# A change to a kernel

A Trainium2 kernel in raw Bass. Each change is traced through the code before it is run; then its result is given, and at the end why.

## The inputs

From the reference program:

~~~python
kernel_name = 'mk_cond_seq_d2_seqx_r2_c563f6'
~~~

The reference program's inputs, by name, type and shape:

~~~text
x: float32 [8, 512, 512]
cond_2048: float32 [8, 1024]
mask_BxSx1_fk1: float32 [8, 512, 1]
mask_BxS_ff1: float32 [8, 512]
L0_cond_ln_w: float32 [512]
L0_cond_ln_b: float32 [512]
L0_cond_Wq: float32 [512, 512]
L0_cond_bq: float32 [512]
L0_cond_Wk: float32 [512, 512]
L0_cond_bk: float32 [512]
L0_cond_Wv: float32 [512, 512]
L0_cond_bv: float32 [512]
L0_cond_W_emb: float32 [1024, 1024]
L0_cond_b_emb: float32 [1024]
L0_cond_ln2_w: float32 [512]
L0_cond_ln2_b: float32 [512]
L0_cond_W_out: float32 [512, 512]
L0_cond_b_out: float32 [512]
L1_cond_norm_w: float32 [512]
L1_cond_norm_b: float32 [512]
L1_cond_q_w: float32 [512, 512]
L1_cond_q_b: float32 [512]
L1_cond_k_w: float32 [512, 512]
L1_cond_k_b: float32 [512]
L1_cond_v_w: float32 [512, 512]
L1_cond_v_b: float32 [512]
L1_cond_emb_w: float32 [1024, 1024]
L1_cond_emb_b: float32 [1024]
L1_cond_sb_norm_w: float32 [512]
L1_cond_sb_norm_b: float32 [512]
L1_cond_out_w: float32 [512, 512]
L1_cond_out_b: float32 [512]
~~~

## The kernel

This version passes the check below. Parts that the changes do not touch are left out, as marked.

~~~python
from contextlib import ExitStack
import concourse.bass as bass
from concourse import mybir
ALU = mybir.AluOpType
ACT = mybir.ActivationFunctionType
AX = mybir.AxisListType
F32 = mybir.dt.float32
FR = mybir.dt.float32r
B, T, D, TE = 8, 512, 512, 1024
NT = T // 128
NC = D // 128
EPS = 1e-5
NEG = 1000000.0
H0, H1 = 8, 16
NG = 4
RM, RX, RE = 96, 98, 100
ADD = (("dve",) * 4, ("pool",) * 4, ("pool", "dve", "pool", "dve"))
class Counter:
    def __init__(self, handle):
        self.h, self.n = handle, 0
    def add(self, k):
        self.n += k
        return (self, self.n)
class Queues:
    def __init__(self, nc, ctx):
        self.nc, self.ctx, self.sems = nc, ctx, {}
        self.q = {e: [] for e in ("pe", "act", "dve", "pool", "sp")}
        self.seen = {e: {} for e in self.q}
    def sem(self, name):
        if name not in self.sems:
            self.sems[name] = Counter(self.ctx.enter_context(self.nc.semaphore("s_" + name)))
        return self.sems[name]
    def put(self, eng, fn, waits=(), sig=None):
        need = []
        for w in flat(waits):
            if self.seen[eng].get(w[0], 0) < w[1]:
                self.seen[eng][w[0]] = w[1]
                need.append(w)
        s = self.sem(sig) if sig else None
        step = 16 if eng == "sp" else 1
        self.q[eng].append((fn, need, s, step))
        return s.add(step) if s else None
    def run(self, eng, e):
        for fn, need, s, step in self.q[eng]:
            for c, v in need:
                e.wait_ge(c.h, v)
            ins = fn(e)
            if s:
                ins.then_inc(s.h, step)
def flat(ws):
    for w in ws:
        if w is None:
            continue
        if isinstance(w, tuple):
            yield w
        else:
            yield from flat(w)
def raw32(ap):
    return ap.bitcast(F32) if ap.dtype == FR else ap
class Ring:
    def __init__(self, bufs, name=""):
        self.bufs, self.name = bufs, name
        self.free = [(i, []) for i in range(len(bufs))]
    def take(self):
        assert self.free, "taken again before its readers were queued"
        i, w = self.free.pop(0)
        return i, self.bufs[i], w
    def release(self, i, *ticks):
        self.free.append((i, list(ticks)))
class Stream:
    def __init__(self, ring, load, items):
        self.ring, self.load, self.items, self.ready = ring, load, items, []
        self.fill()
    def fill(self):
        while self.items and self.ring.free:
            j, raw, w = self.ring.take()
            rows, src = self.items.pop(0)
            self.ready.append((j, raw, self.load(f"l_{self.ring.name}{j}", raw[0:rows, :], src, w)))
    def get(self):
        return self.ready.pop(0)
    def done(self, j, *ticks):
        self.ring.release(j, *ticks)
        self.fill()
def interleave(*gens):
    live = [[g, (b - a) / total, a] for g, total, a, b in gens if g is not None]
    while live:
        it = min(live, key=lambda x: x[2])
        try:
            it[2] += next(it[0]) * it[1]
        except StopIteration:
            live.remove(it)
def chain(*gens):
    for g in gens:
        if g is not None:
            yield from g
def cond_two_layers(nc, A, out):
    ctx = ExitStack()
    with ctx:
        Q = Queues(nc, ctx)
        put = Q.put
        def sb(name, shape, dt=F32, c=ctx):
            return c.enter_context(nc.sbuf_tensor(name, shape, dt))
        md = nc.dram_tensor("mask_scratch", [2, B, T], F32, kind="Internal").ap()
        qkd = nc.dram_tensor("stack_scratch", [2, 2, 2, 128, T], F32, kind="Internal").ap()
        x1d = nc.dram_tensor("x1_scratch", [B, T, D], F32, kind="Internal").ap()
        Wh = {n: sb("Wh_" + n, [128, NC, D], FR) for n in "qkvo"}
        Wl = {n: sb("Wl_" + n, [128, NC, D], FR) for n in "qkvo"}
        xin = sb("xin", [128, NT, D])
        xTh = sb("xTh", [128, NC, T], FR)
        xTl = sb("xTl", [128, NC, T], FR)
        yb = sb("yb", [128, NT, D])
        sTh = sb("sTh", [128, NC, T], FR)
        sTl = sb("sTl", [128, NC, T], FR)
        tbr = Ring([sb("tb0", [128, D]), sb("tb1", [128, D])])
        vt = Ring([sb("vt0", [128, D]), sb("vt1", [128, D])])
        wr = Ring([sb(f"wr{i}", [128, D]) for i in range(4)], "w")
        bvB = sb("bvB", [128, D])
        boB = sb("boB", [128, D])
        ident = sb("ident", [128, 128])
        ones = sb("ones", [128, 32])
        mhalf = sb("mhalf", [128, NT])
        cols = sb("cols", [128, 24])
        bqc = sb("bqc", [128, NC])
        bkc = sb("bkc", [128, NC])
        mk = sb("mk", [128, B, NT])
        mod = sb("mod", [128, 2, NC, B])
        cT = sb("cT", [128, 8, B])
        cS = sb("cS", [128, 8, B])
        cU = sb("cU", [128, 8, B])
        st = sb("st", [128, 2, NT, 6])
        mv = sb("mv", [128, 2, NT, 2])
        ve = sb("ve", [128, 2, NT])
        rs = sb("rs", [128, 2, NT])
        nm = sb("nm", [128, 2, NT])
        c0 = ExitStack()
        mB = Ring([sb("mB0", [128, T], c=c0)])
        ET = sb("ET", [128, NC, T], c=c0)
        Eh = sb("Eh", [128, NT, D], FR, c=c0)
        El = sb("El", [128, NT, D], FR, c=c0)
        vh = sb("vh", [128, NT, D], FR, c=c0)
        vl = sb("vl", [128, NT, D], FR, c=c0)
        eq = sb("eq", [128, NT, D], c=c0)
        qh = Ring([sb("qh0", [128, T], FR, c=c0), sb("qh1", [128, T], FR, c=c0)])
        ql = Ring([sb("ql0", [128, T], FR, c=c0), sb("ql1", [128, T], FR, c=c0)])
        bqB = sb("bqB", [128, D], c=c0)
        Af = sb("Af", [128, NC, 64], c=c0)
        Ah = sb("Ah", [128, NC, 130], FR, c=c0)
        Al = sb("Al", [128, NC, 130], FR, c=c0)
        qmx = sb("qmx", [128, 2, H0], c=c0)
        kmx = sb("kmx", [128, 2, NC], c=c0)
        kmb = sb("kmb", [128, 2, NC], c=c0)
        knb = sb("knb", [128, 2, NC], c=c0)
        ksm = sb("ksm", [128, 2, NC], c=c0)
        krc = sb("krc", [128, 2, NC], c=c0)
        yrc = sb("yrc", [128, 4], c=c0)
        c0.close()
        c1 = ctx
        Qs = [sb(f"Qs{i}", [128, 4, T], FR, c=c1) for i in range(2)]
        Ks = [sb(f"Ks{i}", [128, 4, T], FR, c=c1) for i in range(2)]
        sg = {n: sb("sg_" + n, [128, 2, T], FR, c=c1) for n in "qk"}
        vf = sb("vf", [128, NT, D], c=c1)
        Pb = Ring([sb(f"Pb{i}", [128, 4, T], c=c1) for i in range(3)])
        rd = sb("rd", [128, NT, NG, 4], c=c1)
        sel = sb("sel", [128, 36], c=c1)
        nx = sb("nx", [128, 2, 16], c=c1)
        nxh = sb("nxh", [16, 128], FR, c=c1)
        nxl = sb("nxl", [16, 128], FR, c=c1)
        ps = [ctx.enter_context(nc.psum_tensor(f"ps{i}", [128, 512], F32)) for i in range(8)]
        work = Ring([ps[0], ps[1]])
        aux = Ring([ps[2], ps[3], ps[4]])
        aux2 = Ring([ps[5], ps[6], ps[7]])
        sbank = Ring([ps[2], ps[3]])
        tbank = Ring([ps[4], ps[5]])
        PV, DEN = ps[6], ps[7]
        t_c = put("pool", lambda e: e.memset(ones[:], 1.0), sig="ones")
        t_c0 = put("pool", lambda e: e.memset(ident[:], 0.0), sig="const")
        t_id = put("pool", lambda e: e.affine_select(out=ident[:], in_=ident[:], compare_op=ALU.not_equal,
                                                     fill=1.0, base=0, pattern=[[-1, 128]],
                                                     channel_multiplier=1), [t_c0], sig="const")
        t_mh = put("pool", lambda e: e.memset(mhalf[:], -0.5), sig="const")
        def load(name, dst, src, waits=()):
            dst, src = raw32(dst), raw32(src)
            return put("sp", lambda e: e.dma_start(dst, src), waits, sig=name)
        t_mk = load("l_mk", mk[:], A["mk"])
        t_cT = load("l_cT", cT[:], A["cT"])
        t = put("act", lambda e: e.activation(cS[:], cT[:], ACT.Tanh, scale=0.5), [t_cT], "c_tanh")
        t2 = put("dve", lambda e: e.tensor_scalar(cU[:], cT[:], 0.5, None, ALU.mult), [t_cT], "c_half")
        t_cS = put("dve", lambda e: e.scalar_tensor_tensor(out=cS[:], in0=cS[:], scalar=1.0, in1=cU[:],
                                                           op0=ALU.add, op1=ALU.mult), [t, t2], "c_silu")
        state = {"set": [], "mod": [], "lnb": [], "cols": [], "bv": [], "bo": [], "bq": [], "bk": [], "w": {},
                 "lnb_use": []}
        wfree = {n: [] for n in "qkvo"}
        yfree = {"yb": [], "sT": []}
        stored = {}
        def prep_cols(L):
            t = load(f"l_cols{L}", cols[:, 0:16], A[f"cols{L}"], [state["cols"]])
            i, lb, lw = vt.take()
            for c in range(NC):
                tl = put("dve", lambda e, c=c: e.tensor_scalar(lb[:, c * 128:(c + 1) * 128], ident[:], 0.0,
                                                               cols[:, 4 + c:5 + c], ALU.mult, ALU.add),
                         [t, t_id, lw], "lnb_b")
            state["cols_in"], state["lnb_in"] = t, tl
            state["lnb"] = [i, lb]
            state["cols"], state["lnb_use"] = [tl], []
        def prep_cols_end():
            vt.release(state["lnb"][0], *state["lnb_use"])
        def w_items(L, names):
            for n in names:
                for k in range(NC):
                    yield 128, A[f"W{n}{L}"][k * 128:(k + 1) * 128, :]
                if n == "k" or (n == "q" and L == 1):
                    yield 128, A[f"b{n}{L}"].partition_broadcast(128)
        def mod_items(L):
            for half in range(2):
                n = slice(half * 512, (half + 1) * 512)
                for k in range(8):
                    yield 128, A[f"We{L}"][k * 128:(k + 1) * 128, n]
                yield B, A[f"be{L}"][n].partition_broadcast(B)
        def prep_w(L, n, raws, bk=None):
            bk = bk or work
            fold = n != "o"
            i, bank, bw = bk.take() if fold else (None, None, [])
            row = bvB if n == "v" else bqB if n == "q" and L == 0 else boB if n == "o" else None
            if row is not None:
                trow = load(f"l_b{n}", row[:], A[f"b{n}{L}"].partition_broadcast(128), [state["b" + n]])
            for kt_ in range(NC):
                j, raw, tr = raws.get()
                sc = cols[:, kt_:kt_ + 1] if fold else 1.0
                hi, lo = Wh[n][:, kt_, :], Wl[n][:, kt_, :]
                th = put("act", lambda e, a=hi, r=raw, s=sc: e.activation(a, r[:], ACT.Identity, scale=s),
                         [tr, state["cols_in"], wfree[n]], f"w_hi")
                tl = put("dve", lambda e, a=lo, h=hi, r=raw, s=sc: e.scalar_tensor_tensor(
                    out=a, in0=r[:], scalar=s, in1=h.bitcast(F32), op0=ALU.mult, op1=ALU.subtract),
                    [tr, th, state["cols_in"], wfree[n]], "w_lo")
                if fold:
                    tm = put("pe", lambda e, k=kt_, r=raw, b_=bank, lb=state["lnb"][1]: e.matmul(
                        b_[:], lb[:, k * 128:(k + 1) * 128], r[:], start=(k == 0), stop=(k == NC - 1)),
                        [tr, state["lnb_in"], bw], "w_bias")
                    raws.done(j, th, tl, tm)
                else:
# ... lines 241 to 254 left out
            else:
# ... lines 256 to 260 left out
                for c in range(NC):
                    td = put("dve", lambda e, r=raw, c=c: e.tensor_tensor(
                        r[:, c * 128:(c + 1) * 128], r[:, c * 128:(c + 1) * 128], ident[:], ALU.mult),
                        [ta, t_id], "b_diag")
                tc = put("dve", lambda e, r=raw, k=col: e.tensor_reduce(
# ... lines 266 to 270 left out
        def prep_mod(L, raws, bk=None, halves=range(2)):
            bk = bk or work
            for half in halves:
                i, bank, bw = bk.take()
                for k in range(8):
                    j, raw, tr = raws.get()
                    tm = put("pe", lambda e, k=k, r=raw, b_=bank: e.matmul(
                        b_[0:B, :], cS[:, k, :], r[:], start=(k == 0), stop=(k == 7)), [tr, t_cS, bw], "e_mm")
                    raws.done(j, tm)
                    yield 0.9
# ... lines 281 to 291 left out
                if half == 0:
                    t1 = put("dve", lambda e, s=src: e.tensor_scalar(mod[:, 0], s, 1.0, 0.5, ALU.add, ALU.mult),
                             [tt, state["mod"]], "e_mod")
                    bk.release(i, t1)
                    state["mod_scale"] = t1
                else:
                    for c in range(NC):
                        t2 = put("dve", lambda e, c=c, s=src: e.tensor_scalar(
                            mod[:, 1, c, :], s[:, c, :], 0.5, None, ALU.mult), [tt, state["mod"]], "e_mod")
                    bk.release(i, t2)
                    for c in range(NC):
                        t3 = put("dve", lambda e, c=c: e.scalar_tensor_tensor(
                            out=mod[:, 1, c, :], in0=mod[:, 0, c, :], scalar=cols[:, 12 + c:13 + c],
                            in1=mod[:, 1, c, :], op0=ALU.mult, op1=ALU.add), [state["mod_scale"], t2, state["cols_in"]], "e_mod")
                    for c in range(NC):
                        t3 = put("dve", lambda e, c=c: e.tensor_scalar(
                            mod[:, 0, c, :], mod[:, 0, c, :], cols[:, 8 + c:9 + c], None, ALU.mult),
                            [t3, state["cols_in"]], "e_mod")
                    state["mod_in"], state["mod"] = t3, []
# ... lines 311 to 314 left out
        def norm(L, src, dst, tin, nm_, res):
# ... lines 316 to 321 left out
            tv = put("dve", lambda e: e.tensor_scalar(ve[:, p, :], mv[:, p, :, 1], EPS, None, ALU.add), [tg], "ln_ve")
            tn = put("dve", lambda e: e.tensor_scalar(nm[:, p, :], mv[:, p, :, 0], -1.0, None, ALU.mult), [tg], "ln_nm")
            tr = put("pool", lambda e: e.tensor_tensor(rs[:, p, :], ve[:, p, :], mhalf[:], ALU.pow), [tv, t_mh, state["set"]],
                     "ln_rs")
            tn = put("pool", lambda e: e.tensor_tensor(nm[:, p, :], nm[:, p, :], rs[:, p, :], ALU.mult), [tn, tr], "ln_nr")
            yield 0.2
            for t in range(NT):
                if L == 0:
                    res.append(put("pool", lambda e, t=t: e.tensor_scalar(
                        dst[:, t, :], src[:, t, :], rs[:, p, t:t + 1], nm[:, p, t:t + 1], ALU.mult, ALU.add),
                        [tn], nm_))
                else:
                    res.append(put("act", lambda e, t=t: e.activation(
                        dst[:, t, :], src[:, t, :], ACT.Identity, scale=rs[:, p, t:t + 1], bias=nm[:, p, t:t + 1]),
                        [tn], nm_))
                yield 0.3
            lnfree[p] = [res[-1]]
        def t4(x):
            return x[:, 0:512].rearrange("p (t n) -> p t n", t=NT)
        def turn(bank, srcs, waits, name):
            for t, s in enumerate(srcs):
                r = put("pe", lambda e, t=t, s=s: e.transpose(bank[:, t * 128:(t + 1) * 128], s, ident[:]),
                        [waits, t_id], name)
            return r
        def product(bank, lh, ll, rh, rl, waits, name, kw=None):
            for k in range(NC):
                def f(e, k=k):
                    e.matmul(bank[:], lh(k), rh(k), start=(k == 0), stop=False)
                    e.matmul(bank[:], lh(k), rl(k), start=False, stop=False)
                    return e.matmul(bank[:], ll(k), rh(k), start=False, stop=(k == NC - 1))
                r = put("pe", f, [waits, kw[k]] if kw else waits, name)
                yield r
        xs = {"free": [], "T": None}
        def xbuf(L, b):
            return xin if L == 0 or b % 2 == 0 else vf
        def load_x(L, b, waits):
            src = A["x"] if L == 0 else x1d
            xs["in", L, b] = load(f"l_x{b % 2}", xbuf(L, b)[:],
                                  src[b].rearrange("(t p) d -> p t d", p=128), waits)
        def norm_x(L, b):
            buf = xbuf(L, b)
            xs["n", L, b] = []
            yield from norm(L, buf, buf, [xs["in", L, b]] * NT, "xn", xs["n", L, b])
        def turn_x(L, b):
# ... lines 366 to 368 left out
            for c in range(NC):
# ... lines 370 to 375 left out
                bk.release(i, th, tl)
                xt.append([th, tl])
                yield 0.5
            xs["turned", L, b] = [tt]
            xs["T"] = xt
            if L == 0 and b + 1 < B:
                load_x(0, b + 1, [tt])
        def channel_major(n, g):
            return (lambda k: Wh[n][:, k, g * 128:(g + 1) * 128], lambda k: Wl[n][:, k, g * 128:(g + 1) * 128],
                    lambda k: xTh[:, k, :], lambda k: xTl[:, k, :])
        def token_major(n, t):
            return (lambda k: xTh[:, k, t * 128:(t + 1) * 128], lambda k: xTl[:, k, t * 128:(t + 1) * 128],
                    lambda k: Wh[n][:, k, :], lambda k: Wl[n][:, k, :])
        ys = {}
        def norm_y(L, b, ty):
            ys["n"] = []
            yield from norm(L, yb, yb, ty, "yn", ys["n"])
        def add_bo(t):
            j, xt, tx = ys["x", t]
            ys["x", t] = (j, xt, put("pool", lambda e: e.tensor_tensor(xt[:], xt[:], boB[:], ALU.add),
                                     [tx, state["bo_in"]], "xb"))
        def silu_y(L, b):
            bk = aux2 if L == 0 else work
            ys["T"] = []
            xsrc = A["x"] if L == 0 else x1d
            for t in range(NT):
                j, xt, xw = wr.take()
                ys["x", t] = (j, xt, load(f"l_w{j}", xt[:], xsrc[b, t * 128:(t + 1) * 128, :], xw))
            for c in range(NC):
                i, bank, bw = bk.take()
                tt = turn(bank, [yb[:, t, c * 128:(c + 1) * 128] for t in range(NT)], [ys["n"], bw], "yn_tr")
                j, th_, thw = tbr.take()
                ta = put("act", lambda e, c=c, b_=bank, o=th_: e.activation(
                    o[:], b_[:], ACT.Tanh, scale=mod[:, 0, c, b:b + 1], bias=mod[:, 1, c, b:b + 1]),
                    [tt, state["mod_in"], thw], "y_tanh")
                yield 0.3
                yv = yb[:, :, c * 128:(c + 1) * 128]
                tu = put("dve", lambda e, c=c, b_=bank, o=yv: e.tensor_scalar(
                    o, t4(b_), mod[:, 0, c, b:b + 1], mod[:, 1, c, b:b + 1], ALU.mult, ALU.add),
                    [tt, ta, state["mod_in"]], "y_u")
                bk.release(i, ta, tu)
                tsf = put("dve", lambda e, o=yv, h=th_: e.scalar_tensor_tensor(
                    out=o, in0=t4(h), scalar=1.0, in1=o, op0=ALU.add, op1=ALU.mult), [ta, tu], "y_s")
                tbr.release(j, tsf)
                yield 0.2
                tsh = put("act", lambda e, c=c, o=yv: e.copy(t4(sTh[:, c, :]), o),
                          [tsf, yfree["sT"]], "s_hi")
                yield 0.1
                tsl = put("dve" if L == 0 else "pool", lambda e, c=c, o=yv: e.tensor_tensor(
                    t4(sTl[:, c, :]), o, t4(sTh[:, c, :].bitcast(F32)), ALU.subtract),
                    [tsf, tsh, yfree["sT"]], "s_lo")
                ys["T"].append([tsh, tsl])
                yield 0.2
                if L == 1:
                    add_bo(c)
            yfree["yb"] = [tsh, tsl]
            state["mod"] = [ta, tu]
        def out_y(L, b, tiles):
            bk = aux2 if L == 0 else work
            for t in tiles:
                if L == 0:
                    add_bo(t)
                j, xt, tx = ys["x", t]
                i, bank, bw = bk.take()
                for tm in product(bank, lambda k, t=t: sTh[:, k, t * 128:(t + 1) * 128],
                                  lambda k, t=t: sTl[:, k, t * 128:(t + 1) * 128],
                                  lambda k: Wh["o"][:, k, :], lambda k: Wl["o"][:, k, :],
                                  [state["w"]["o"], bw], "o_mm", ys["T"]):
                    yield 0.65
                to = put("dve", lambda e, x=xt, b_=bank: e.tensor_tensor(x[:], b_[:], x[:], ALU.add), [tm, tx], "o_add")
                bk.release(i, to)
                dst = x1d if L == 0 else out
                tst = load(f"st{j}", dst[b, t * 128:(t + 1) * 128, :], xt[:], [to])
                wr.release(j, tst)
                stored.setdefault((L, b), []).append(tst)
            state["bo"] = [tx]
            yfree["sT"] = [tm]
            wfree["o"] = [tm]
# ... lines 454 to 459 left out
        def load_m0(b):
            im, mrow_, mw = mB.take()
            r0["m", b] = (im, mrow_, load("l_mB", mrow_[:], A["m0"][b].partition_broadcast(128), mw))
        def mask_m0(b):
            im, m, tm_ = r0["m", b]
            r0["m", b] = (im, m, put("dve", lambda e: e.tensor_scalar(m[:], m[:], 1.0, NEG, ALU.subtract, ALU.mult),
                                     [tm_], "mB"))
        def k0(b):
# ... lines 468 to 494 left out
        def v0(b):
            for t in range(NT):
# ... lines 497 to 507 left out
                tl = put("dve", lambda e, v=vb, t=t: e.scalar_tensor_tensor(
                    out=vl[:, t, :], in0=v[:], scalar=mk[:, b, t:t + 1], in1=vh[:, t, :].bitcast(F32),
                    op0=ALU.mult, op1=ALU.subtract), [ta, th, f0["v"]], "v_lo")
                vt.release(j, th, tl)
            wfree["v"] = [tm]
            state["bv"] = [ta]
            r0["v", b] = [th, tl]
        def q0(b):
            for t in range(NT):
# ... lines 517 to 524 left out
                tx = put("dve", lambda e, v=v3, t=t: e.tensor_reduce(qmx[:, t % 2, :], v, AX.X, ALU.max),
                         [ta, f0["qs"][t % 2]], "q_max")
                tsb = put("pool", lambda e, v=v3, t=t: e.tensor_tensor(
                    v, v, qmx[:, t % 2, :].unsqueeze(2).to_broadcast([128, H0, 64]), ALU.subtract), [tx], "q_sub")
                f0["qs"][t % 2] = [tsb]
# ... lines 530 to 550 left out
        def state0(b):
# ... lines 552 to 554 left out
                def f(e, g=g, b_=bank):
                    n = slice(g * 128, (g + 1) * 128)
                    for t in range(NT):
                        e.matmul(b_[:, n], Eh[:, t, n], vh[:, t, n], start=(t == 0), stop=False)
                        e.matmul(b_[:, n], Eh[:, t, n], vl[:, t, n], start=False, stop=False)
                        r = e.matmul(b_[:, n], El[:, t, n], vh[:, t, n], start=False, stop=(t == NT - 1))
                    return r
# ... lines 562 to 566 left out
            for h in range(2):
                r_ = slice(64 * h, 64 * h + 64)
                tf = put("dve", lambda e, r_=r_, h=h, b3=b3: e.tensor_tensor(
                    Af[r_], b3[r_, :, 64 * h:64 * h + 64],
                    krc[r_, p, :].unsqueeze(2).to_broadcast([64, NC, 64]), ALU.mult),
                    [ta, r0["krc", b], f0["A"]], "A_sc")
                tz.append(tf)
                th2 = put("act", lambda e, r_=r_, h=h: e.copy(Ah[r_, :, 64 * h:64 * h + 64], Af[r_]),
                          [tf, f0["A"], t_as], "A_hi")
# ... lines 576 to 582 left out
        def y0(b):
            held = None
            for g in range(NC + 1):
# ... lines 586 to 598 left out
                if held is not None:
                    hg, jh, ah, jl, al, th, tl = held
                    for half in range(2):
                        i, bank, bw = aux2.take()
                        def f(e, half=half, g=hg, b_=bank, ah=ah, al=al):
                            for u in range(2):
                                t = 2 * half + u
                                n, o = slice(t * 128, (t + 1) * 128), b_[:, u * 130:(u + 1) * 130]
                                e.matmul(o, ah[:, n], Ah[:, g, :], start=True, stop=False)
                                e.matmul(o, ah[:, n], Al[:, g, :], start=False, stop=False)
                                r = e.matmul(o, al[:, n], Ah[:, g, :], start=False, stop=True)
                            return r
                        tm = put("pe", f, [th, tl, r0["A", b], bw], "y_mm")
                        y3 = bank[:, 0:260].rearrange("p (u n) -> p u n", u=2)
                        tr = put("dve", lambda e, y3=y3: e.reciprocal(
                            yrc[:].rearrange("p (u h) -> p u h", u=2), y3[:, :, 128:130]),
                            [tm, f0.get("yrc", [])], "y_rc")
                        o4 = yb[:, 2 * half:2 * half + 2, hg * 128:(hg + 1) * 128]
                        ty = put("dve", lambda e, o4=o4, y3=y3: e.tensor_tensor(
                            o4.rearrange("p u (h d) -> p u h d", h=2),
                            y3[:, :, 0:128].rearrange("p u (h d) -> p u h d", h=2),
                            yrc[:].rearrange("p (u h) -> p u h", u=2).unsqueeze(3).to_broadcast([128, 2, 2, 64]),
                            ALU.mult), [tr, yfree["yb"]], "y_sc")
                        aux2.release(i, ty)
                        f0["yrc"] = [ty]
                        yield 0.45
                    qh.release(jh, tm)
# ... lines 626 to 628 left out
            f0["A"] = [tm]
            r0["y", b] = [ty] * NT
        s1 = {"stack": {0: [], 1: []}, "qsg": [], "ksg": [], "v": [], "Ps": [], "yT": [], "dT": [], "nx": {0: [], 1: []},
              "mr": [], "rd": [], "nxd": [], "pv": [], "den": []}
        r1 = {}
        mf = {}
        def begin1(after):
            im, mt_, mw = vt.take()
            mrow, mrh, mrl = mt_[0:B, :], sg["q"][0:B, 0, :], sg["q"][0:B, 1, :]
            tm_ = load("l_mr", mrow, A["m1"], mw)
            t1 = put("dve", lambda e: e.tensor_scalar(mrow, mrow, 1.0, NEG, ALU.subtract, ALU.mult), [tm_], "mr")
            t2 = put("act", lambda e: e.copy(mrh, mrow), [t1, after], "mr_hi")
            t3 = put("dve", lambda e: e.tensor_tensor(mrl, mrow, mrh.bitcast(F32), ALU.subtract),
                     [t1, t2, after], "mr_lo")
            mf["m"] = [load("l_mrs0", md[0], mrh, [t2]), load("l_mrs1", md[1], mrl, [t3])]
            s1["qsg"] = mf["m"]
            vt.release(im, t2, t3)
            prev = t_sel
            for i in range(2):
                ta = put("pool", lambda e, i=i: e.memset(Qs[i][RM:RM + 32].bitcast(F32), 1.0), [after, prev], "st_set")
                tb_ = prev = put("pool", lambda e, i=i: e.memset(Ks[i][RM:RM + 32].bitcast(F32), 1.0),
                                 [after, ta], "st_set")
                s1["stack"][i] = [ta, tb_]
            state["set"] = [tb_]
            mf["after"] = after
        def v1(b, tiles=range(NT)):
            for t in tiles:
                i, bank, bw = work.take()
                for tm in product(bank, *token_major("v", t), [state["w"]["v"], bw], "v_mm", xs["T"]):
                    yield 0.65
                j, vb, vw = vt.take()
                ta = put("dve", lambda e, v=vb, b_=bank: e.tensor_tensor(v[:], b_[:], bvB[:], ALU.add),
                         [tm, state["bv_in"], vw], "v_add")
                work.release(i, ta)
                yield 0.2
                tv = put("act", lambda e, v=vb, t=t: e.activation(
                    xbuf(1, b)[:, t, :], v[:], ACT.Identity, scale=mk[:, b, t:t + 1]),
                    [ta, t_mk1, xs["turned", 1, b], mf["after"]], "v_out")
                vt.release(j, tv)
            wfree["v"] = [tm]
            r1["v", b] = [tv]
        def qk1(b, g):
            par = (4 * b + g) % 2
            for n in "qk":
                col = bqc if n == "q" else bkc
                i, bank, bw = work.take()
                for tm in product(bank, *channel_major(n, g), [state["w"][n], bw], n + "_mm", xs["T"]):
                    yield 0.65
                hi, lo = sg[n][:, 0, :], sg[n][:, 1, :]
                th = put("act", lambda e, a=hi, b_=bank, c=col: e.activation(
                    a, b_[:], ACT.Identity, bias=c[:, g:g + 1]),
                    [tm, s1[n + "sg"], mf["after"], state["b" + n + "_in"]], n + "_hi")
                yield 0.3
                tl = put("dve", lambda e, a=lo, h=hi, b_=bank, c=col: e.scalar_tensor_tensor(
                    out=a, in0=b_[:], scalar=c[:, g:g + 1], in1=h.bitcast(F32),
                    op0=ALU.add, op1=ALU.subtract), [tm, th, s1[n + "sg"], mf["after"]], n + "_lo")
                work.release(i, th, tl)
                ts = load(f"stq_{n}{par}", qkd[par, "qk".index(n)].rearrange("s p n -> p s n"), sg[n][:],
                          [th, tl, r1.get(("ld", n, par))])
                s1[n + "sg"] = [ts]
                r1[n, b, g] = ts
            if g == NG - 1:
                xs["free"] = [tm]
        def stack1(b, g):
            par = (4 * b + g) % 2
            free = [s1["stack"][par], mf["after"]]
            r1["stack", b, g] = []
            for n, S, rows in (("q", Qs[par], (0, 0, 1)), ("k", Ks[par], (0, 1, 0))):
                for r, p in enumerate(rows):
                    td = load(f"stk{n}{par}", S[32 * r:32 * r + 32, :, :],
                              qkd[par, "qk".index(n), p].rearrange("(j r) n -> r j n", r=32),
                              [r1[n, b, g], free])
                r1["ld", n, par] = [td]
                r1["stack", b, g].append(td)
            if g < 2:
                td = load(f"stm{par}", Ks[par][RM:RM + 2, :, :],
                          md[:, b, :].unsqueeze(1).to_broadcast([2, 4, T]), [mf["m"], free])
                r1["stack", b, g].append(td)
        def max1(b, g):
            par = (4 * b + g) % 2
            for j in range(4):
                for t in range(NT):
                    i, bank, bw = sbank.take()
                    tm = put("pe", lambda e, j=j, t=t, b_=bank: e.matmul(
                        b_[:], Qs[par][0:RX, j, t * 128:(t + 1) * 128], Ks[par][0:RX, j, :], start=True, stop=True),
                        [r1["stack", b, g], bw], "S")
                    tx = put("dve", lambda e, j=j, t=t, b_=bank: e.tensor_reduce(
                        nx[:, par, j * NT + t:j * NT + t + 1], b_[:], AX.X, ALU.max, negate=True),
                        [tm, s1["nx"][par], mf["after"]], "S_max")
                    sbank.release(i, tx)
                    yield 0.216
            yield 0.3
            i, bank, bw = sbank.take()
            tt = put("pe", lambda e, b_=bank: e.transpose(b_[0:16, 0:128], nx[:, par, :], ident[:]), [tx, bw], "nx_tr")
            th = put("act", lambda e, b_=bank: e.copy(nxh[:], b_[0:16, 0:128]), [tt, s1["nxd"]], "nx_hi")
            yield 0.1
            tl = put("dve", lambda e, b_=bank: e.tensor_tensor(
                nxl[:], b_[0:16, 0:128], nxh[:].bitcast(F32), ALU.subtract),
                [tt, th, s1["nxd"]], "nx_lo")
            sbank.release(i, th, tl)
            s1["nx"][par] = [tt]
            for r, src in ((RX, nxh), (RX + 1, nxl)):
                td = load(f"nxd{par}", Qs[par][r:r + 1, :, :].rearrange("p j (t n) -> p (j t) n", t=NT),
                          src[:], [th, tl, tm])
            s1["nxd"] = [td]
            r1["nx", b, g] = [td]
        def att1(b, g, after_st):
            par = (4 * b + g) % 2
            prev = None
            def pv(m, pb, te):
                def f(e, m=m, pb=pb):
                    for j in range(4):
                        h = 4 * g + j
                        r = e.matmul(PV[32 * j:32 * j + 32, :], xbuf(1, b)[:, m, h * 32:(h + 1) * 32], pb[:, j, :],
                                     start=(m == 0), stop=(m == NT - 1))
                    return r
                return put("pe", f, [te, r1["v", b], s1["pv"]], "PV")
            def add(j, m, acc, pb, pte, tk):
                eng = ADD[m - 1][j]
                return put(eng, lambda e: e.tensor_tensor(acc[:, j, :], acc[:, j, :], pb[:, j, :], ALU.add),
                           [pte[j], tk[j]], f"Ps_{eng}")
            tk = None
            for m in range(NT + 1):
                if m < NT:
                    ip, pb, pw = Pb.take()
                    te = []
                    for j in range(4):
                        i, bank, bw = tbank.take()
                        tm = put("pe", lambda e, j=j, m=m, b_=bank: e.matmul(
                            b_[:], Ks[par][0:RE, j, m * 128:(m + 1) * 128], Qs[par][0:RE, j, :], start=True, stop=True),
                            [r1["nx", b, g], bw], "ST")
                        te.append(put("act", lambda e, j=j, b_=bank, pb=pb: e.activation(
                            pb[:, j, :], b_[:], ACT.Exp), [tm, pw, mf["after"]], "P"))
                        tbank.release(i, te[-1])
                        yield 0.216
                        if m >= 2:
                            tk[j] = add(j, m - 1, pk, prev[2], prev[3], tk)
                    if m == NT - 1:
                        s1["stack"][par] = [tm]
                        if after_st is not None:
                            after_st()
                if prev is not None:
                    pm, pip, ppb, pte = prev
                    tpv = pv(pm, ppb, pte)
                    yield 1.1
                    if pm == 0:
                        ik, pk, tk = pip, ppb, [tpv] * 4
                    elif m < NT:
                        Pb.release(pip, tpv, *tk)
                if m < NT:
                    prev = (m, ip, pb, te)
            for j in range(4):
                tk[j] = add(j, NT - 1, pk, ppb, pte, tk)
            Pb.release(pip, tpv, *tk)
            iy, yT, yw = vt.take()
            tcy = put("act", lambda e: e.copy(yT[:], PV[:]), [tpv, yw], "yT")
            if g == NG - 1 and b + 2 < B:
                load_x(1, b + 2, [tpv, stored[0, b + 2]])
            r1["tail", b, g] = (iy, yT, tcy, tk, ik, pk)
        def tail1(b, g):
            iy, yT, tcy, tps, ik, pk = r1["tail", b, g]
            yield 0.2
            ta = turn(PV, [yT[:, t * 128:(t + 1) * 128] for t in range(NT)], [tcy], "y1_tr")
            vt.release(iy, ta)
            yield 0.1
            ty = put("act", lambda e: e.copy(yb[:, :, g * 128:(g + 1) * 128],
                                             PV[:].rearrange("p (t n) -> p t n", t=NT)), [ta, yfree["yb"]], "y1")
            s1["pv"] = [ty]
            yield 0.9
            def f(e):
                for j in range(4):
                    r = e.matmul(DEN[32 * j:32 * j + 32, :], sel[:, 4 - g:36 - g], pk[:, j, :],
                                 start=(g == 0), stop=(g == NG - 1))
                return r
            td = put("pe", f, [tps, s1["den"], t_sel], "den")
            Pb.release(ik, td)
            yield 1.1
            if g == NG - 1:
                idt, dT, dw = vt.take()
                tcd = put("act", lambda e: e.copy(dT[:], DEN[:]), [td, dw], "dT")
                yield 1.0
                tb_ = turn(DEN, [dT[:, t * 128:(t + 1) * 128] for t in range(NT)], [tcd], "d1_tr")
                vt.release(idt, tb_)
                tr = put("dve", lambda e: e.reciprocal(
                    rd[:].rearrange("p t g j -> p t j g"),
                    DEN[:].rearrange("p (t j l) -> p t j l", t=NT, j=4)[:, :, :, 0:4]),
                    [tb_, s1["rd"], mf["after"]], "rd")
                s1["den"] = [tr]
                ys_ = []
                for t in range(NT):
                    ys_.append(put("dve", lambda e, t=t: e.tensor_tensor(
                        yb[:, t, :].rearrange("p (h l) -> p h l", h=H1),
                        yb[:, t, :].rearrange("p (h l) -> p h l", h=H1),
                        rd[:, t, :, :].rearrange("p g j -> p (g j)").unsqueeze(2).to_broadcast([128, H1, 32]),
                        ALU.mult), [ty, tr], "y1_sc"))
                    yield 0.4
                s1["rd"] = [ys_[-1]]
                yield from norm_y(1, b, ys_)
        def run(*gs):
            for _ in chain(*gs):
                pass
        spare = Ring([ET[:, c, :] for c in range(NC)], "x")
        def begin_w1():
            load_x(1, 0, [stored[0, 0], xs["turned", 0, B - 1]])
            spare.free = [(i, f0["ET"]) for i, _ in spare.free]
            prep_cols(1)
            return Stream(spare, load, [*w_items(1, "qkv")])
        load_x(0, 0, [])
        load_m0(0)
        prep_cols(0)
        w0 = Stream(wr, load, [*w_items(0, "kvqo"), *mod_items(0)])
        interleave((chain(prep_w(0, "k", w0), turn_x(0, 0)), 8.2, 0, 1), (norm_x(0, 0), 3.0, 0, 0.3))
        mask_m0(0)
        for b in range(B):
            past, first = b >= 1, b == 0
            interleave((k0(b), 10.4, 0, 1), (y0(b - 1) if past else None, 6.8, 0.05, 1),
                       (norm_x(0, b + 1) if b + 1 < B else None, 3.0, 0.3, 0.9),
                       (chain(prep_w(0, "v", w0, aux2), prep_w(0, "q", w0, aux2)) if first else None, 10.0, 0.2, 1))
            if first:
                prep_cols_end()
            interleave((v0(b), 11.6, 0, 1), (turn_e0(b), 3.2, 0.1, 0.8),
                       (norm_y(0, b - 1, r0["y", b - 1]) if past else None, 3.0, 0, 0.8),
                       (prep_w(0, "o", w0, aux2) if first else None, 4.0, 0, 1))
            interleave((q0(b), 11.6, 0, 1), (state0(b), 2.6, 0.35, 1),
                       (silu_y(0, b - 1) if past else None, 3.2, 0, 0.75),
                       (prep_mod(0, w0, aux2) if first else None, 16.2, 0, 1))
            if b + 1 == B:
                w1 = begin_w1()
            interleave((out_y(0, b - 1, range(NT)) if past else None, 10.4, 0.05, 1),
                       (turn_x(0, b + 1), 3.2, 0, 0.9) if b + 1 < B else
                       (chain(prep_w(1, "q", w1), prep_w(1, "k", w1)), 10.0, 0, 0.9),
                       (norm_x(1, 0) if b + 1 == B else None, 3.0, 0.4, 1))
        t_mk1 = load("l_mk1", mk[:], A["mk1"], [r0["v", B - 1]])
        interleave((prep_w(1, "v", w1), 5.0, 0, 0.9), (y0(B - 1), 6.8, 0, 1))
        prep_cols_end()
        after = list(flat([[w for _, w in spare.free], f0["A"], f0["E"], f0["v"], f0["eq"], f0["ET"], f0["yrc"], f0["ks"][0], f0["ks"][1],
                           r0["krc", B - 1], f0["Aw"], state["bq"], state["bk"]]))
        t_sel = put("pool", lambda e: e.memset(sel[:], 0.0), after, "sel")
        t_sel = put("pool", lambda e: e.memset(sel[:, 4:5], 1.0), [t_sel], "sel")
        begin1(after)
        load_x(1, 1, [stored[0, 1], after])
        interleave((chain(turn_x(1, 0), qk1(0, 0)), 9.0, 0, 1),
                   (chain(norm_y(0, B - 1, r0["y", B - 1]), silu_y(0, B - 1)), 6.2, 0, 1))
        stack1(0, 0)
        interleave((chain(v1(0), qk1(0, 1)), 15.6, 0, 1), (out_y(0, B - 1, range(NT)), 10.4, 0.2, 1))
        stack1(0, 1)
        last_psum = [w for r in (aux, aux2) for _, w in r.free]
        for r in (sbank, tbank):
            r.free = [(i, last_psum) for i in range(2)]
        s1["pv"], s1["den"] = list(last_psum), list(last_psum)
        w1 = Stream(wr, load, [*w_items(1, "o"), *mod_items(1)])
        run(max1(0, 0))
        seq = [(b, g) for b in range(B) for g in range(NG)]
        for n, (b, g) in enumerate(seq):
            nx1 = seq[n + 1] if n + 1 < len(seq) else None
            nx2 = seq[n + 2] if n + 2 < len(seq) else None
            fill, cost = [], 0.1
            if nx2:
                fill.append(qk1(*nx2))
                cost += 5.8
            if b == 0 and g < 3:
                fill += [prep_w(1, "o", w1) if g == 0 else prep_mod(1, w1, None, [g - 1])]
                cost += 4.0 if g == 0 else 8.1
            if g == 0 and b >= 1:
                fill += [silu_y(1, b - 1)]
                cost += 3.8
            if g == 1 and b + 1 < B:
                fill += [turn_x(1, b + 1)]
                cost += 3.2
            if g in (1, 2) and b >= 1:
                fill += [out_y(1, b - 1, range(2 * g - 2, 2 * g))]
                cost += 5.2
            if g in (2, 3) and b + 1 < B:
                fill += [v1(b + 1, range(0, 1) if g == 2 else range(1, NT))]
                cost += 2.6 if g == 2 else 7.8
            interleave((att1(b, g, (lambda: stack1(*nx2)) if nx2 else None), 7.8, 0.03, 1),
                       (tail1(*seq[n - 1]) if n else None, 2.3 if seq[n - 1][1] < NG - 1 else 7.9, 0, 0.3 if seq[n - 1][1] < NG - 1 else 0.4),
                       (norm_x(1, b + 1) if g == 0 and b + 1 < B else None, 3.0, 0.2, 0.9),
                       (max1(*nx1) if nx1 else None, 3.5, 0.1, 0.7),
                       (chain(*fill) if fill else None, cost, 0, min(1, 0.7 * cost / 5.8)))
        run(tail1(B - 1, NG - 1), silu_y(1, B - 1), out_y(1, B - 1, range(NT)))
        for j in range(4):
            c = Q.sem(f"st{j}")
            Q.q["sp"].append((lambda e: None, [(c, c.n)], None, 16))
        block = ctx.enter_context(nc.Block())
        @block.sync
        def _(e):
            Q.run("sp", e)
        @block.gpsimd
        def _(e):
            Q.run("pool", e)
        @block.scalar
        def _(e):
            Q.run("act", e)
        @block.vector
        def _(e):
            Q.run("dve", e)
        @block.tensor
        def _(e):
            Q.run("pe", e)
def kernel(**inputs):
    import numpy as np
    import concourse.bacc as bacc
    from concourse import mybir as mb
    from concourse.bass_utils import run_bass_kernel_spmd
    g = {k: np.asarray(v) for k, v in inputs.items()}
    def col(v):
        return v.reshape(NC, 128).T
    def mcol(m):
        return np.ascontiguousarray(m.reshape(B, NT, 128).transpose(2, 0, 1))
    P0, P1 = "L0_cond_", "L1_cond_"
    a = {
        "x": g["x"],
        "m0": g["mask_BxSx1_fk1"].reshape(B, T),
        "m1": g["mask_BxS_ff1"],
        "mk": mcol(g["mask_BxSx1_fk1"]),
        "mk1": mcol(g["mask_BxS_ff1"]),
        "cT": np.ascontiguousarray(g["cond_2048"].T.reshape(8, 128, B).transpose(1, 0, 2)),
        "cols0": np.concatenate([col(g[P0 + n]) for n in ("ln_w", "ln_b", "ln2_w", "ln2_b")], axis=1),
        "cols1": np.concatenate([col(g[P1 + n]) for n in ("norm_w", "norm_b", "sb_norm_w", "sb_norm_b")], axis=1),
        "Wq0": g[P0 + "Wq"], "bq0": g[P0 + "bq"], "Wk0": g[P0 + "Wk"], "bk0": g[P0 + "bk"],
        "Wv0": g[P0 + "Wv"], "bv0": g[P0 + "bv"], "We0": g[P0 + "W_emb"], "be0": g[P0 + "b_emb"],
        "Wo0": g[P0 + "W_out"], "bo0": g[P0 + "b_out"],
        "Wq1": g[P1 + "q_w"], "bq1": g[P1 + "q_b"], "Wk1": g[P1 + "k_w"], "bk1": g[P1 + "k_b"],
        "Wv1": g[P1 + "v_w"], "bv1": g[P1 + "v_b"], "We1": g[P1 + "emb_w"], "be1": g[P1 + "emb_b"],
        "Wo1": g[P1 + "out_w"], "bo1": g[P1 + "out_b"],
    }
    nc = bacc.Bacc("TRN2", target_bir_lowering=False, num_devices=1)
    arrays, aps = {}, {}
    for n, v in a.items():
        v = np.ascontiguousarray(v)
        arrays["in_" + n] = v
        aps[n] = nc.dram_tensor("in_" + n, v.shape, mb.dt.from_np(v.dtype), kind="ExternalInput").ap()
    out = nc.dram_tensor("out_0", (B, T, D), mb.dt.float32, kind="ExternalOutput").ap()
    cond_two_layers(nc, aps, out)
    r = run_bass_kernel_spmd(nc, [arrays], core_ids=[0])
    return r.results[0]["out_0"]
~~~

## The check

Each version is built for the chip and then run in the instruction-level simulator with its race detector on. The run must end, and the outputs must be finite and agree with the reference within bounds. A version can fail by a data race, a semaphore race, a deadlock, NaN or inf, wrong values, a read of memory that it has not written, or a refusal by the build. The simulator fills memory that was never written with NaN and refuses most reads of bytes that still belong to an earlier tile.

## Change 1, to the kernel above

~~~diff
--- before.py
+++ after.py
@@ -14,7 +14,7 @@
 H0, H1 = 8, 16
 NG = 4
 RM, RX, RE = 96, 98, 100
-ADD = (("dve",) * 4, ("pool",) * 4, ("pool", "dve", "pool", "dve"))
+ADD = (("pool",) * 4, ("pool",) * 4, ("pool", "dve", "pool", "dve"))
 class Counter:
     def __init__(self, handle):
         self.h, self.n = handle, 0
@@ -816,13 +816,13 @@
                 s1["den"] = [tr]
                 ys_ = []
                 for t in range(NT):
-                    ys_.append(put("dve", lambda e, t=t: e.tensor_tensor(
+                    ys_.append(put("pool" if t % 2 else "dve", lambda e, t=t: e.tensor_tensor(
                         yb[:, t, :].rearrange("p (h l) -> p h l", h=H1),
                         yb[:, t, :].rearrange("p (h l) -> p h l", h=H1),
                         rd[:, t, :, :].rearrange("p g j -> p (g j)").unsqueeze(2).to_broadcast([128, H1, 32]),
                         ALU.mult), [ty, tr], "y1_sc"))
                     yield 0.4
-                s1["rd"] = [ys_[-1]]
+                s1["rd"] = ys_[-2:]
                 yield from norm_y(1, b, ys_)
         def run(*gs):
             for _ in chain(*gs):
@@ -902,8 +902,8 @@
                 fill += [v1(b + 1, range(0, 1) if g == 2 else range(1, NT))]
                 cost += 2.6 if g == 2 else 7.8
             interleave((att1(b, g, (lambda: stack1(*nx2)) if nx2 else None), 7.8, 0.03, 1),
-                       (tail1(*seq[n - 1]) if n else None, 2.3 if seq[n - 1][1] < NG - 1 else 7.9, 0, 0.3 if seq[n - 1][1] < NG - 1 else 0.4),
-                       (norm_x(1, b + 1) if g == 0 and b + 1 < B else None, 3.0, 0.2, 0.9),
+                       (tail1(*seq[n - 1]) if n else None, 2.3 if seq[n - 1][1] < NG - 1 else 7.9, 0, 0.3 if seq[n - 1][1] < NG - 1 else 0.5),
+                       (norm_x(1, b + 1) if g == 0 and b + 1 < B else None, 3.0, 0.5, 1),
                        (max1(*nx1) if nx1 else None, 3.5, 0.1, 0.7),
                        (chain(*fill) if fill else None, cost, 0, min(1, 0.7 * cost / 5.8)))
         run(tail1(B - 1, NG - 1), silu_y(1, B - 1), out_y(1, B - 1, range(NT)))
~~~

### Trace

1. Hunks in order.
   - `ADD[0]` goes from four "dve" to four "pool". This touches the `acc[:, j, :]` slices of the `Pb` buffers and the semaphores `Ps_pool` and `Ps_dve`.
   - The `y1_sc` multiplies alternate: t=0 and t=2 on dve, t=1 and t=3 on pool. They touch `yb`, `rd` and the semaphore `y1_sc`.
   - `s1["rd"]` holds the last two ticks instead of one.
   - In `interleave`, the end of the last-group `tail1` window moves from 0.4 to 0.5, and the `norm_x` window moves from 0.2–0.9 to 0.5–1. Queue order changes.

2. `ADD[0]`: are the accumulations still ordered? At m=2, `tk[j] = add(j, m - 1, pk, prev[2], prev[3], tk)` uses `ADD[0][j]`, which is now pool. It waits `[pte[j], tk[j]]` with `tk = [tpv] * 4`, so both the PV read of the first buffer and the Exp write of the second precede it. At m=3 the add is on pool and waits for its own slice's `Ps_pool` tick. In the closing loop m=4, `ADD[2]` gives pool for j=0 and 2, and dve for j=1 and 3; the dve adds wait on the `Ps_pool` tick of their slice. The signal is `f"Ps_{eng}"`, so each of these semaphores has one incrementing engine. `Pb.release(pip, tpv, *tk)` takes four ticks of the current adds. The chain closes, and the operands are SBUF, which pool may read.

3. The windows: can reordering create a cycle? `put` appends to an engine list and waits only on ticks returned by earlier `put` calls, so generation order is one order that satisfies every wait. `interleave` drains all its generators, so `norm_x(1, b+1)` is still queued at g=0 before `turn_x(1, b+1)` at g=1. No deadlock appears from this.

4. The split multiply: are its operands legal and its inputs ready? `yb` and `rd` are SBUF tensors, so the pool form reads no PSUM. Both engines wait `[ty, tr]`: `ty` is act's last copy into `yb`, and `tr` is the dve reciprocal. The tiles `yb[:, t, :]` are disjoint and `rd` is only read. The four multiplies themselves do not collide.

5. What does the tick of each multiply mean? All four use `"y1_sc"`, and `Q.sem(sig)` returns one Counter per name. The first use is batch 0, queued by `tail1(0, 3)` while attention (1,0) is queued. The ticks are: t=0 (dve) is 1, t=1 (pool) is 2, t=2 (dve) is 3, t=3 (pool) is 4. At run time each instruction does `then_inc(s.h, 1)` on its own completion. Nothing orders pool's t=1 against dve's t=0 or t=2, since both lists wait only on `ty` and `tr`. Value 1 can come from dve t=0 or pool t=1; value 2 from dve 0 and dve 2, or from one of each. Only 4 has a single meaning. For batch 1 the values are 5 to 8 with the same ambiguity, and for the last batch 29 to 32.

6. Does anything wait on an ambiguous value? `yield from norm_y(1, b, ys_)` passes the list as `tin` to `norm`. The lines of `norm` that consume `tin` are left out. `norm_x` passes `[xs["in", L, b]] * NT`, which indicates one tick per tile. Whichever form consumes the list, `flat` walks the entries and `put` appends every value above `seen`, so a combined list also emits waits at 1, 2, 3 and then 4. The reciprocal of the next batch waits on `s1["rd"] = ys_[-2:]`, values 3 and 4; if dve had not already recorded them, it would emit a wait at 3.

7. Does a wait at 4 repair the intermediate ones? For `rd` reuse it does: 4 means all four reads are finished. For a per-tile reader it would not. A reader of tile 1 waiting for 2 passes after dve t=0 and t=2 while pool still works on tile 1. Pool also now carries four more adds per group, and the Trainium skill's GPSIMD page puts two-input elementwise work at about half the Vector engine's speed, so that order is plausible. The page on the architecture says engines synchronize only through semaphores, so no queue order helps.

8. Does the earlier code share a semaphore between engines this way? `s_lo` is on dve for L=0 and pool for L=1, which are separate phases; `Ps_` is split by engine. The concurrent sharing in `y1_sc` is new, within one batch.

9. Weighing: the adds, the windows and `rd` reuse close. The shared `y1_sc` does not: two unordered engines increment it, and intermediate waits can be met by different increments. This exists on every schedule. A stale read of `yb` is its consequence and depends on timing and on the unseen consuming lines. The forecast is a semaphore race at the first batch's scaling, with a data race as the second possibility.

Verdict before the run: it fails with a semaphore race (chance of passing: 4 in 100).

### Result

The version failed with a data race.

~~~text
RaceCondition: Single-core race (core 0)
READ(yb) without proper synchronization with prior op WRITE(yb) which is Pool instruction #220, but this READ is only synchronized with Pool instructions through #219.
Prior Instruction I-1754 :  PL TensorTensor wait:S[s_rd]>=1 out=[dt.float32@yb_set+512:[[2048, 128], [1, 512]]] in=[dt.float32@yb_set+512:[[2048, 128], [1, 512]], dt.float32@rd_set+16:[[64, 128], [1, 16], [0, 32]]] op=AluOpType.mult  update:S[s_y1_sc]++1
Current Instruction I-8296 : DVE BNStats wait:S[s_y1_sc]>=2 out=[dt.float32@st_set+6:[[48, 128], [1, 6]]] in=[dt.float32@yb_set+512:[[2048, 128], [1, 512]]]  update:S[s_ln_st]++1
~~~

## Trying a fix

Steps 5 to 7 found this fault: DVE BNStats I-8296 reads tile 1 at `yb_set+512` after `S[s_y1_sc]>=2`, which both dve multiplies can satisfy before Pool I-1754 writes it. Each engine needs its own counter; the split can stay.

~~~diff
--- before.py
+++ after.py
@@ -821,5 +821,5 @@
                         yb[:, t, :].rearrange("p (h l) -> p h l", h=H1),
                         rd[:, t, :, :].rearrange("p g j -> p (g j)").unsqueeze(2).to_broadcast([128, H1, 32]),
-                        ALU.mult), [ty, tr], "y1_sc"))
+                        ALU.mult), [ty, tr], f"y1_sc{t % 2}"))
                     yield 0.4
                 s1["rd"] = ys_[-2:]
~~~

Even tiles now count on `y1_sc0`, raised only by dve, and odd tiles on `y1_sc1`, raised only by pool, so tile 1 waits for pool's first increment. `ys_[-2:]` holds the last tick of each engine, which covers all four reads of `rd`. One semaphore is added, and the total likely fits. The remaining risk is a second fault in the moved `norm_x` window, since the first lines of `norm` are left out. Chance of passing: 90 in 100.

The patched version passed the check.

The run confirms the cure: dve and pool each raise a counter of their own. The patched version was not run on a chip. The split of the multiplies stays and no ordering beyond what is needed is added. The `ADD` and window hunks were run only together with the rest, so neither is proven alone. The count of semaphores rested on "likely", and the run shows that it fits.

## Why change 1 failed

The deciding rule comes from the code and the message: a tick proves the instruction it was returned for done only if the count cannot reach it without that instruction's increment. In the kernel before the change all four multiplies were on dve, so one engine made all the increments, in its queue order.

A chip could be harmed: the Trainium skill's architecture overview says engines synchronize only through semaphores, so BNStats may read unscaled values (not run).

The trace in hindsight. Steps 5 to 7 reach the mechanism. Step 9 went wrong in ranking the result: "The forecast is a semaphore race at the first batch's scaling, with a data race as the second possibility". It assumed, unchecked, that the ambiguous wait itself would be reported before the read that it fails to guard.

The lines of `norm` that consume the ticks are left out; that the read of tile 1 follows a wait at 2 is known from the message.

Step 5 lists the sources of value 2 incompletely: pool's t=1 and t=3 can also make it, since nothing orders dve's t=0 before them. Its finding that the value is ambiguous stands. Step 7 decides and holds.

To carry over. When a change splits work that shares one counting semaphore across two engines, check for each wait whether the count could be reached without the increment of the instruction waited for, by any mix of the engines' other increments, then name the buffer read behind that wait: the unordered read is what may be reported, as a data race.
